# A change to a kernel

A Trainium2 kernel in raw Bass. Each change is traced through the code before it is run; then its result is given, and at the end why.

## The inputs

From the reference program:

~~~python
kernel_name = 'mk_flamingo_gated_d2_seqx_r8_1dc51c'
~~~

The reference program's inputs, by name, type and shape:

~~~text
x: float32 [4, 256, 128]
ctx_1024: float32 [4, 256, 128]
g_xattn: float32 [2]
g_ffn: float32 [2]
L0_xattn_Wq: float32 [128, 128]
L0_xattn_Wk: float32 [128, 128]
L0_xattn_Wv: float32 [128, 128]
L0_xattn_gru_wih: float32 [384, 128]
L0_xattn_gru_whh: float32 [384, 128]
L0_xattn_gru_bih: float32 [384]
L0_xattn_gru_bhh: float32 [384]
L0_xattn_slot_norm_w: float32 [128]
L0_xattn_input_norm_w: float32 [128]
L0_ffn_gate_w: float32 [8, 128]
L0_ffn_We: float32 [8, 128, 128]
L1_xattn_Wq: float32 [128, 64]
L1_xattn_bq: float32 [64]
L1_xattn_Wk: float32 [128, 64]
L1_xattn_bk: float32 [64]
L1_xattn_Wv: float32 [128, 64]
L1_xattn_bv: float32 [64]
L1_xattn_Wo: float32 [1024, 128]
L1_xattn_bo: float32 [128]
L1_ffn_W1: float32 [8, 128, 512]
L1_ffn_b1: float32 [8, 512]
L1_ffn_W2: float32 [8, 512, 128]
L1_ffn_b2: float32 [8, 128]
L1_ffn_Wr: float32 [128, 8]
L1_ffn_br: float32 [8]
~~~

## The kernel

This version passes the check below. Parts that the changes do not touch are left out, as marked.

~~~python
import concourse.bass as bass
from concourse import mybir
from contextlib import ExitStack
def flamingo_gated_two_layer_kernel(
    nc: bass.Bass,
    x_in: bass.AP, ctx_in: bass.AP, g_xattn: bass.AP, g_ffn: bass.AP,
    a0_Wq: bass.AP, a0_Wk: bass.AP, a0_Wv: bass.AP,
    gru_wih: bass.AP, gru_whh: bass.AP, gru_bih: bass.AP, gru_bhh: bass.AP,
    slot_norm_w: bass.AP, input_norm_w: bass.AP,
    f0_gate_w: bass.AP, f0_We: bass.AP,
    a1_Wq: bass.AP, a1_bq: bass.AP, a1_Wk: bass.AP, a1_bk: bass.AP,
    a1_Wv: bass.AP, a1_bv: bass.AP, a1_Wo: bass.AP, a1_bo: bass.AP,
# ... lines 13 to 15 left out
):
# ... lines 17 to 22 left out
    B, S, D = x_in.shape
    T = B * S
    P = 128
    NT = T // P
    HT = NT // 2
    HW = HT * P
    BH = B // 2
    MT = S // P
    G3 = 3
    NE = f0_We.shape[0]
    DH = a1_Wq.shape[1]
    NHEAD = a1_Wo.shape[0] // DH
# ... lines 35 to 38 left out
    QSCALE = float(DH) ** -0.5
    RMS_EPS, LN_EPS = 1e-6, 1e-5
    R_BIH, R_BHH, R_SW, R_IW = 0, 3, 6, 7
    NROW_A = 8
    R_BQ, R_BK, R_BV, R_B1 = 0, 1, 2, 3
    R_B2 = R_B1 + NE * NC
    R_GW = R_B2 + NE
    NROW = R_GW + NE
    x_v = x_in.rearrange("b (t p) d -> p (b t) d", p=P)
# ... lines 48 to 52 left out
    with ctx:
        def sb(name, shape, dt=f32):
            return ctx.enter_context(nc.sbuf_tensor(name, shape, dt))
        def sem(name):
            return ctx.enter_context(nc.semaphore(name))
        ident = sb("ident", [P, P])
        neg_half = sb("neg_half", [P, NT])
# ... lines 60 to 65 left out
        vec = sb("vec", [P, NROW])
# ... lines 67 to 72 left out
        bq_s = sb("bq_s", [DH, 1])
# ... lines 74 to 76 left out
        x_tok = sb("x_tok", [P, NT, D])
# ... lines 78 to 90 left out
        wq1 = sb("wq1", [P, DH])
        wk1 = sb("wk1", [P, DH])
        wv1 = sb("wv1", [P, DH])
        wv1T = sb("wv1T", [DH, D])
        wo1 = sb("wo1", [DH, NHEAD, D])
# ... lines 96 to 99 left out
        gwh = sb("gwh", [P, NE], f32r)
        gwl = sb("gwl", [P, NE], f32r)
# ... lines 102 to 108 left out
        css = sb("css", [P, NT])
        cse = sb("cse", [P, NT])
        crs = sb("crs", [P, NT])
# ... lines 112 to 130 left out
        zs = sb("zs", [P, T])
        t1 = sb("t1", [P, T])
        t2 = sb("t2", [P, T])
        nn = sb("nn", [P, T])
        xn_tok = sb("xn_tok", [P, NT, D])
        xnT = sn
        ctxT = pnT
        kT1 = nn[0:DH, :]
        qT1 = sq[0:DH, :]
# ... lines 140 to 147 stand in the diff
        m8 = sb("m8", [P, NT, 8])
        ix = sb("ix", [P, NT, 8], u32)
        ixf = sb("ixf", [P, NT, 8])
        dl = sb("dl", [P, NT])
        ed = sb("ed", [P, NT])
        den = sb("den", [P, NT])
        wa = sb("wa", [P, NT])
        wag = sb("wag", [P, NT])
        wbg = sb("wbg", [P, NT])
# ... lines 157 to 170 left out
        b2s = [sb(f"b2s{s}", [P, 1]) for s in range(2)]
        wbc = [tr, tz]
        NH = 4
        hh = [sb(f"hh{s}", [P, T], f32r) for s in range(NH)]
        hl = [sb(f"hl{s}", [P, T], f32r) for s in range(NH)]
        ygated = t2
        o_tok = upd_tok
        PS = ctx.enter_context(nc.psum_tensor("PS", [P, 8, 512], f32))
        SC = PS[:, 0:4, :].rearrange("p (h b) c -> p h b c", h=2)
# ... lines 180 to 186 stand in the diff
        rows_clear, id_clear, id_ready, consts = sem("rows_clear"), sem("id_clear"), sem("id_ready"), sem("consts")
        stored = sem("stored")
        vecA_ps, vecA_ready = sem("vecA_ps"), sem("vecA_ready")
        vecT, vec_ready, tg_ready, bias_ready = sem("vecT"), sem("vec_ready"), sem("tg_ready"), sem("bias_ready")
        we0_high, we0_ready, bias_added = sem("we0_high"), sem("we0_ready"), sem("bias_added")
        gw_high = sem("gw_high")
        slotsT_ps, gw_split, xh_ready, xl_ready = (sem(n) for n in ("slotsT_ps", "gw_split", "xh_ready", "xl_ready"))
        mq_ps, mq_ready, wT_ps, wT_ready, gxw_ps, gxw_ready = (sem(n) for n in (
            "mq_ps", "mq_ready", "wT_ps", "wT_ready", "gxw_ps", "gxw_ready"))
        css_ready, cse_ready, crs_ready, pn_ready = sem("css_ready"), sem("cse_ready"), sem("crs_ready"), sem("pn_ready")
        pnT_ps, pnT_ready, kq_ps, kq_ready = sem("pnT_ps"), sem("pnT_ready"), sem("kq_ps"), sem("kq_ready")
        wos_step, gT1_ps, gT1_ready = sem("wos_step"), sem("gT1_ps"), sem("gT1_ready")
        wv1T_ps, wv1T_ready, wvo_ps, wvo_ready = sem("wv1T_ps"), sem("wv1T_ready"), sem("wvo_ps"), sem("wvo_ready")
        ctxT_ps, ctxT_ready, kT1_ps, kT1_ready = sem("ctxT_ps"), sem("ctxT_ready"), sem("kT1_ps"), sem("kT1_ready")
        vo1_ps, vo1_ready, ob_ps, ob_ready = sem("vo1_ps"), sem("vo1_ready"), sem("ob_ps"), sem("ob_ready")
        ln_var = [sem(f"ln_var{k}") for k in range(4)]
        ln_rstd = [sem(f"ln_rstd{k}") for k in range(4)]
        ln_norm = [sem(f"ln_norm{k}") for k in range(4)]
        ln_back = [sem(f"ln_back{k}") for k in range(4)]
        ln_out = [sem(f"ln_out{k}") for k in range(4)]
        slots_ready, sq_ready, ms_ps, mse_ready, rst_ready, rb_ps, sn_ready = (sem(n) for n in (
            "slots_ready", "sq_ready", "ms_ps", "mse_ready", "rst_ready", "rb_ps", "sn_ready"))
        score_ps, max_ready, exp_ready, pv_ready, upd_ps, upd_tok_ready, updT_ps, updT_ready = (sem(n) for n in (
            "score_ps", "max_ready", "exp_ready", "pv_ready", "upd_ps", "upd_tok_ready", "updT_ps", "updT_ready"))
        gr_ps, gn_ps, gz_ps, tr_ready, tz_ready, cand_in, cand_ready = (sem(n) for n in (
            "gr_ps", "gn_ps", "gz_ps", "tr_ready", "tz_ready", "cand_in", "cand_ready"))
        ghn_ps, cand_state = sem("ghn_ps"), sem("cand_state")
        hn_ready, zg_ready = sem("hn_ready"), sem("zg_ready")
# ... lines 215 to 221 stand in the diff
            "mask_ready", "lg1_ps", "sh_ready", "ex_ready", "gw1_ready"))
        w_high, w_ready, w1_ps, hh_ready, gelu_ready, hl_ready, h_used, w1_ready, w2_high, y1_gated, y1_added = (sem(n) for n in (
            "w_high", "w_ready", "w1_ps", "hh_ready", "gelu_ready", "hl_ready", "h_used", "w1_ready", "w2_high", "y1_gated", "y1_added"))
        oT_ps, o_ready = sem("oT_ps"), sem("o_ready")
        block = ctx.enter_context(nc.Block())
        def cols(h):
            return slice(h * HW, (h + 1) * HW)
        def tiles(h):
            return slice(h * HT, (h + 1) * HT)
# ... lines 231 to 238 left out
            (R_IW, 1, row(input_norm_w)),
        ]
        row_loads = [
            (R_BQ, 1, row(a1_bq), DH),
            (R_BK, 1, row(a1_bk), DH),
            (R_BV, 1, row(a1_bv), DH),
            (R_B1, NE * NC, f1_b1.rearrange("e (c d) -> (e c) d", d=P), P),
            (R_B2, NE, f1_b2, P),
            (R_GW, NE, f0_gate_w, P),
# ... lines 248 to 254 stand in the diff
            for r, n, src in row_loads_a:
                sp.dma_start(rows_a[r:r + n, :], src).then_inc(ld_rows_a, 16)
            sp.dma_start(whh[:, :, :], gru_whh.rearrange("(g p) d -> p g d", p=P)).then_inc(ld_gru, 16)
            sp.dma_start(wih[:, :, :], gru_wih.rearrange("(g p) d -> p g d", p=P)).then_inc(ld_gru, 16)
            sp.dma_start(wv0[:, :], a0_Wv).then_inc(ld_wv0, 16)
            sp.dma_start(we0[:, :, :], f0_We.rearrange("e d m -> d e m")).then_inc(ld_f0, 16)
            sp.dma_start(wr1[:, :], f1_Wr).then_inc(ld_f0, 16)
            sp.wait_ge(rows_clear, 1)
            for r, n, src, w in row_loads:
                sp.dma_start(rows[r:r + n, 0:w], src).then_inc(ld_rows, 16)
            sp.dma_start(g_raw[:, 0:2], g_xattn.partition_broadcast(P)).then_inc(ld_gate, 16)
            sp.dma_start(g_raw[:, 2:4], g_ffn.partition_broadcast(P)).then_inc(ld_gate, 16)
            sp.dma_start(br_bc[:, :], f1_br.partition_broadcast(P)).then_inc(ld_bc, 16)
            sp.dma_start(bo_bc[:, :], a1_bo.partition_broadcast(P)).then_inc(ld_bc, 16)
            sp.dma_start(wo1[:, :, :], a1_Wo.rearrange("(n p) d -> p n d", p=DH)).then_inc(ld_a1, 16)
            for dst, src in ((wq1, a1_Wq), (wk1, a1_Wk), (wv1, a1_Wv)):
                sp.dma_start(dst[:, :], src).then_inc(ld_a1, 16)
            for s in range(2):
                sp.dma_start(w1r[s][:, :], W1_v[:, s, :]).then_inc(ld_ffn[s], 16)
                sp.dma_start(w2r[s][:, :, :], W2_v[:, s, :, :]).then_inc(ld_ffn[s], 16)
            sp.wait_ge(gT1_ready, 1)
            sp.dma_start(gates_dram, gT1[:, :]).then_inc(gates_stored, 16)
            sp.wait_ge(gates_stored, 16)
            for s in range(2):
                sp.dma_start(wbc[s][:, :], gates_dram[s, :].partition_broadcast(P)).then_inc(ld_gates[s], 16)
            with sp.Fori(1, NE // 2) as i:
                for s in range(2):
                    sp.wait_ge(w_ready, 4 * i + 2 * s - 2)
                    sp.dma_start(w1r[s][:, :], W1_v[:, bass.ds(2 * i + s, 1), :]).then_inc(ld_ffn[s], 16)
                    sp.dma_start(w2r[s][:, :, :], W2_v[:, bass.ds(2 * i + s, 1), :, :]).then_inc(ld_ffn[s], 16)
                    sp.wait_ge(y1_gated, 4 * i + 2 * s - 2)
                    sp.dma_start(wbc[s][:, :], gates_dram[bass.ds(2 * i + s, 1), :].rearrange("a t -> (a t)")
                                 .partition_broadcast(P)).then_inc(ld_gates[s], 16)
            for h in range(2):
                sp.wait_ge(o_ready, h + 1)
                sp.dma_start(out_v[:, tiles(h), :], o_tok[:, tiles(h), :]).then_inc(stored, 16)
            sp.wait_ge(stored, 32)
        @block.gpsimd
        def _(pool):
# ... lines 294 to 296 left out
            pool.memset(inv_d[:, :], 1.0 / D)
            pool.memset(neg_half[:, :], -0.5).then_inc(consts, 1)
            pool.wait_ge(id_clear, 1)
            pool.affine_select(out=ident[:, :], in_=ident[:, :], compare_op=ALU.not_equal, fill=1.0,
                               base=0, pattern=[[-1, P]], channel_multiplier=1).then_inc(id_ready, 1)
            pool.iota(iota8[:, :], pattern=[[1, NE]], base=0, channel_multiplier=0,
                      allow_small_or_imprecise_dtypes=True).then_inc(consts, 1)
            pool.wait_ge(consts, 2)
            for h in range(2):
# ... lines 306 to 313 stand in the diff
                                   ALU.pow).then_inc(rst_ready, 1)
            slot_rstd(1, 0)
            pool.wait_ge(ld_f0, 32)
            pool.tensor_copy(we0h[:, :, :], we0[:, :, :]).then_inc(we0_high, 1)
            pool.tensor_copy(wrh[:, :], wr1[:, :]).then_inc(we0_high, 1)
            pool.wait_ge(we0_high, 2)
            pool.tensor_tensor(we0l[:, :, :], we0[:, :, :], we0h[:, :, :].bitcast(f32), ALU.subtract).then_inc(we0_ready, 1)
            pool.tensor_tensor(wrl[:, :], wr1[:, :], wrh[:, :].bitcast(f32), ALU.subtract).then_inc(we0_ready, 1)
            def slot_trip(it):
# ... lines 323 to 327 left out
            while n > 1:
                n //= 2
                k += 1
                pool.tensor_tensor(wo1[:, 0:n, :], wo1[:, 0:n, :], wo1[:, n:2 * n, :], ALU.add).then_inc(wos_step, 1)
# ... lines 332 to 335 left out
            def token_rstd(k, h):
                pool.wait_ge(ln_var[k], h + 1)
                pool.tensor_tensor(rs[:, k, tiles(h)], ve[:, k, tiles(h)], neg_half[:, 0:HT],
                                   ALU.pow).then_inc(ln_rstd[k], 1)
            def split_weights(i, s, first):
# ... lines 341 to 344 left out
                pool.tensor_tensor(w1h[s][:, :], w1r[s][:, :], ones[:, :].to_broadcast([P, HID]), ALU.mult).then_inc(w_high, 1)
                pool.tensor_copy(b1s[s][:, :], vec[:, bass.ds(R_B1 + NC * (2 * i + s), NC)]).then_inc(w_high, 1)
                pool.wait_ge(w_high, 2 * (2 * i + s) + 2)
                pool.tensor_tensor(w1l[s][:, :], w1r[s][:, :], w1h[s][:, :].bitcast(f32), ALU.subtract).then_inc(w1_ready, 1)
                if not first:
                    pool.wait_ge(h_used, NC * (2 * i + s - 1))
                    pool.wait_ge(y1_gated, 2 * (2 * i + s - 1))
                pool.tensor_tensor(w2h[s][:, :, :], w2r[s][:, :, :],
                                   ones[:, :].rearrange("p (a b) -> p a b", a=1).to_broadcast([P, NC, D]), ALU.mult).then_inc(w2_high, 1)
                pool.tensor_copy(b2s[s][:, :], vec[:, bass.ds(R_B2 + 2 * i + s, 1)]).then_inc(w2_high, 1)
                pool.wait_ge(w2_high, 2 * (2 * i + s) + 2)
                pool.tensor_tensor(w2l[s][:, :, :], w2r[s][:, :, :], w2h[s][:, :, :].bitcast(f32), ALU.subtract).then_inc(w_ready, 2)
            def add_experts(t):
                k = t % 2
# ... lines 359 to 368 stand in the diff
            split_weights(0, 0, True)
            for t in range(NT):
                add_experts(t)
                if t == HT + 1:
                    token_rstd(2, 0)
            token_rstd(2, 1)
            split_weights(0, 1, True)
            token_rstd(3, 0)
            token_rstd(3, 1)
            with pool.Fori(1, NE // 2) as i:
                for s in range(2):
                    split_weights(i, s, False)
        @block.scalar
        def _(act):
            act.wait_ge(ld_c, 16)
# ... lines 384 to 390 stand in the diff
            act.activation(sq[:, cols(0)], slots[:, cols(0)], ACT.Square).then_inc(sq_ready, 1)
            act.wait_ge(pnT_ps, 1)
            act.activation(pnT[:, cols(0)], PS[:, 1, :], ACT.Copy).then_inc(pnT_ready, 1)
            act.wait_ge(ln_back[0], 2)
            act.activation(slots[:, cols(1)], PS[:, 2, :], ACT.Copy).then_inc(slots_ready, 1)
            act.wait_ge(pnT_ps, 2)
            act.activation(pnT[:, cols(1)], PS[:, 3, :], ACT.Copy).then_inc(pnT_ready, 1)
            act.wait_ge(vecA_ready, 1)
            for h, bank in ((0, HN_), (1, R_)):
# ... lines 400 to 408 left out
            def slot_exp(n, h, b):
                act.wait_ge(max_ready, 2 * n - 1 + b)
                for m in range(MT):
                    t = h * HT + b * MT + m
# ... lines 413 to 419 left out
            def copy_updates(n, h, b):
                c = slice(h * HW + b * S, h * HW + (b + 1) * S)
# ... lines 422 to 433 left out
            def candidate_tanh(n, h):
                act.wait_ge(cand_in, n)
                act.activation(nn[:, cols(h)], t2[:, cols(h)], ACT.Tanh,
                               bias=vec_a[:, R_BIH + 2:R_BIH + 3]).then_inc(cand_ready, 1)
            act.wait_ge(ld_gate, 32)
# ... lines 439 to 473 left out
            act.activation(vec[:, :], PS[:, 7, 0:NROW], ACT.Copy).then_inc(vec_ready, 1)
            act.wait_ge(wv1T_ps, 1)
            act.activation(wv1T[:, :], PS[0:DH, 6, 0:D], ACT.Copy).then_inc(wv1T_ready, 1)
            act.wait_ge(vec_ready, 1)
            act.activation(gwh[:, :], vec[:, R_GW:R_GW + NE], ACT.Copy).then_inc(gw_high, 1)
            act.wait_ge(wvo_ps, 1)
            act.activation(wvo[:, :], PS[:, 7, 0:D], ACT.Copy).then_inc(wvo_ready, 1)
            for h in range(2):
                act.wait_ge(kT1_ps, h + 1)
                act.activation(kT1[:, cols(h)], PS[0:DH, 4 + h, :], ACT.Identity,
                               bias=vec[0:DH, R_BK:R_BK + 1]).then_inc(kT1_ready, 1)
# ... lines 485 to 492 left out
            for t in range(NT):
                act.wait_ge(y0_ps, 2 * t + 2)
                if t >= 2:
                    act.wait_ge(y0_pair, t - 1)
# ... lines 497 to 499 left out
                last.then_inc(ys_ready, 1)
            def norm_columns(h):
                act.wait_ge(ln_back[2], h + 1)
                act.activation(xnT[:, cols(h)], PS[:, 2 * h + 1, :], ACT.Copy).then_inc(ln_out[2], 1)
            def queries(h):
                act.wait_ge(q1_ps, h + 1)
                act.activation(qT1[:, cols(h)], PS[0:DH, 2 * h, :], ACT.Identity, scale=QSCALE,
                               bias=bq_s[:, 0:1]).then_inc(q1_ready, 1)
            def exp1(h, b):
                act.wait_ge(max1_ready, BH * h + b + 1)
                for m in range(MT):
                    t = h * HT + b * MT + m
                    last = act.activation(E[:, t, :], SC[:, h, b, m * S:(m + 1) * S],
                                          ACT.Exp, bias=neg_max[:, t:t + 1], accum_out=row_sum[:, t:t + 1])
                last.then_inc(exp1_ready, 1)
            def weights_to_keys(h, b):
                act.wait_ge(pT1_ps, BH * h + b + 1)
                act.activation(pT1[:, :, h * HW + b * S:h * HW + (b + 1) * S],
                               SC[:, h, b, :].rearrange("p (m q) -> p m q", m=MT), ACT.Copy).then_inc(pT1_ready, 1)
# ... lines 519 to 529 stand in the diff
            weights_to_keys(1, 1)
            norm_high(3, 0)
            norm_high(3, 1)
            def expert_pair(i, first):
                for u in range(2 * NC):
                    s, c = u // NC, u % NC
                    n = 2 * NC * i + u + 1
                    if first and u == 2:
                        act.wait_ge(sh_ready, 1)
# ... lines 539 to 549 left out
        def _(dve):
            steps = [0]
            def link(ins):
                steps[0] += 1
                ins.then_inc(dve_step, 1)
                dve.wait_ge(dve_step, steps[0])
            def ln_stats(k, h):
                for j in range(HT):
                    last = dve.bn_stats(st[:, k, h * HT + j, :], x_tok[:, h * HT + j, :])
                link(last)
                for j in range(HT):
                    last = dve.bn_aggr(mv[:, k, h * HT + j, :], st[:, k, h * HT + j, :])
                link(last)
                dve.tensor_scalar_add(ve[:, k, tiles(h)], mv[:, k, tiles(h), 1], LN_EPS).then_inc(ln_var[k], 1)
            def ln_normalise(k, h):
                dve.wait_ge(ln_rstd[k], h + 1)
                for j in range(HT):
                    t = h * HT + j
                    last = dve.tensor_scalar(xn_tok[:, t, :], x_tok[:, t, :], mv[:, k, t, 0:1], rs[:, k, t:t + 1],
                                             ALU.subtract, ALU.mult)
                last.then_inc(ln_norm[k], 1)
            def norm_low(k, h, n):
# ... lines 572 to 583 stand in the diff
            dve.wait_ge(vecA_ready, 1)
# ... lines 585 to 592 stand in the diff
            link(dve.tensor_tensor(b_sum[:, :], vec_a[:, R_BIH:R_BIH + 2], vec_a[:, R_BHH:R_BHH + 2], ALU.add))
            dve.tensor_scalar_mul(b_hn[:, :], vec_a[:, R_BHH + 2:R_BHH + 3], 0.5)
            dve.tensor_scalar_mul(b_gate[:, :], b_sum[:, :], 0.5).then_inc(bias_ready, 1)
            def slot_ms(n, h):
                dve.wait_ge(ms_ps, n)
                dve.tensor_scalar_add(mse[:, tiles(h)], SC[:, h, 0, 0:HT], RMS_EPS).then_inc(mse_ready, 1)
            def slot_norm(n, h):
                dve.wait_ge(rb_ps, n)
                dve.tensor_tensor(sn[:, cols(h)], SC[:, h, 1, :], slots[:, cols(h)], ALU.mult).then_inc(sn_ready, 1)
# ... lines 602 to 604 left out
            def slot_trip(it, first=False):
# ... lines 606 to 610 left out
                def batch(h, b):
                    return slice(h * HT + b * MT, h * HT + (b + 1) * MT)
                def slot_max(n, h, b):
                    dve.wait_ge(score_ps, 2 * n - 1 + b)
                    dve.tensor_reduce(neg_max[:, batch(h, b)], SC[:, h, b, :].rearrange("p (m k) -> p m k", m=MT),
                                      AX_X, ALU.max, negate=True).then_inc(max_ready, 1)
                def slot_values(n, h, b):
# ... lines 618 to 622 left out
                    dve.tensor_tensor(pv[:, t, 0:D], pn_tok[:, t, :], inv.to_broadcast([P, MT, D]),
                                      ALU.mult).then_inc(pv_ready, 1)
                def scale_updates(n, h, b):
                    t = batch(h, b)
                    dve.wait_ge(upd_ps, 2 * n - 1 + b)
                    u = SC[:, h, b, 0:MT * (D + 1)].rearrange("p (t c) -> p t c", c=D + 1)
                    loop_link(dve.tensor_scalar_add(su[:, t].rearrange("p (t a) -> p t a", a=1), u[:, :, D:D + 1], RMS_EPS))
                    loop_link(dve.reciprocal(siv[:, t], su[:, t]))
                    dve.tensor_tensor(upd_tok[:, t, :], u[:, :, 0:D],
                                      siv[:, t].rearrange("p (t a) -> p t a", a=1).to_broadcast([P, MT, D]),
                                      ALU.mult).then_inc(upd_tok_ready, 1)
                def candidate_state(n, h):
# ... lines 635 to 637 left out
                    ins = dve.scalar_tensor_tensor(t1[:, c], tr[:, c], 1.0, hn[:, c], ALU.add, ALU.mult)
                    ins.then_inc(cand_state, 1)
                def candidate(n, h):
# ... lines 641 to 643 left out
                    dve.tensor_tensor(t2[:, c], PS[:, XN_, :], t1[:, c], ALU.add).then_inc(cand_in, 1)
                def keep_slots(n, h):
                    c = cols(h)
                    dve.wait_ge(zg_ready, n)
                    loop_link(dve.tensor_tensor(zs[:, c], zg[:, c], slots[:, c], ALU.mult))
                def new_slots(n, h):
                    c = cols(h)
                    dve.wait_ge(cand_ready, n)
                    loop_link(dve.scalar_tensor_tensor(t1[:, c], zg[:, c], 1.0, nn[:, c], ALU.subtract, ALU.mult))
                    dve.tensor_tensor(slots[:, c], zs[:, c], t1[:, c], ALU.subtract).then_inc(slots_ready, 1)
# ... lines 654 to 676 left out
                slot_ms(a + 2, 0)
                keep_slots(b, 1)
                new_slots(b, 1)
                assert k[0] == LOOP_STEPS
            slot_trip(0, True)
            with dve.Fori(1, ITERS) as it:
                slot_trip(it)
            dve.wait_ge(tg_ready, 1)
            for h in range(2):
# ... lines 686 to 709 stand in the diff
            dve.wait_ge(lg0_ps, 1)
            link(dve.tensor_copy(lg[:, :, :], PS[:, 0, 0:NT * NE].rearrange("p (t e) -> p t e", t=NT)))
            for t in range(NT):
                last = dve.max(m8[:, t, :], lg[:, t, :])
            link(last)
            dve.tensor_tensor(dl[:, :], m8[:, :, 1], m8[:, :, 0], ALU.subtract).then_inc(dl_ready, 1)
            for t in range(NT):
                last = dve.max_index(ix[:, t, :], m8[:, t, :], lg[:, t, :])
            link(last)
            link(dve.tensor_copy(ixf[:, :, :], ix[:, :, :]))
# ... lines 720 to 722 left out
            link(dve.tensor_scalar_add(den[:, :], ed[:, :], 1.0))
            link(dve.reciprocal(wa[:, :], den[:, :]))
            link(dve.tensor_scalar(wag[:, :], wa[:, :], tg[:, 2:3], None, ALU.mult))
            link(dve.tensor_tensor(wbg[:, :], ed[:, :], wag[:, :], ALU.mult))
            dve.tensor_tensor(q1[:, :, :], q1[:, :, :], over_experts(wag[:, :]), ALU.mult)
            link(dve.tensor_tensor(q2[:, :, :], q2[:, :, :], over_experts(wbg[:, :]), ALU.mult))
            gw0_ins = dve.tensor_tensor(gw0[:, :, :], q1[:, :, :], q2[:, :, :], ALU.add)
            gw0_ins.then_inc(gw0_ready, 1)
            dve.wait_ge(gw0_ready, 1)
            def first_experts(t):
                dve.wait_ge(y0_ps, 2 * t + 1)
                y = [PS[:, 4 + 2 * (t % 2), e * D:(e + 1) * D] for e in range(HT)]
                w = [gw0[:, t, e:e + 1] for e in range(HT)]
                dve.scalar_tensor_tensor(x_tok[:, t, :], y[0], w[0], x_tok[:, t, :], ALU.mult, ALU.add).then_inc(y0_sum, 1)
                dve.tensor_scalar(odd_acc[:, t, :], y[1], w[1], None, ALU.mult).then_inc(y0_sum, 1)
                dve.wait_ge(y0_sum, 3 * t + 1)
                dve.scalar_tensor_tensor(x_tok[:, t, :], y[2], w[2], x_tok[:, t, :], ALU.mult, ALU.add).then_inc(y0_sum, 1)
# ... lines 740 to 762 stand in the diff
                t = h * HT + b * MT
                dve.tensor_reduce(neg_max[:, t:t + MT], SC[:, h, b, :].rearrange("p (m k) -> p m k", m=MT),
                                  AX_X, ALU.max, negate=True).then_inc(max1_ready, 1)
# ... lines 766 to 789 stand in the diff
                link(dve.tensor_tensor(lg[:, :, :], PS[:, 4, 0:NT * NE].rearrange("p (t e) -> p t e", t=NT),
                                       br_bc[:, :].rearrange("p (a e) -> p a e", a=1).to_broadcast([P, NT, NE]), ALU.add))
                for t in range(NT):
                    last = dve.max(m8[:, t, :], lg[:, t, :])
                link(last)
                dve.tensor_tensor(q2[:, :, :], lg[:, :, :], m8[:, :, 0:1].to_broadcast([P, NT, NE]),
                                  ALU.subtract).then_inc(sh_ready, 1)
                dve.tensor_tensor(gw1[:, :, :], lg[:, :, :], m8[:, :, 1:2].to_broadcast([P, NT, NE]),
                                  ALU.is_ge).then_inc(mask_ready, 1)
            def gates1():
                dve.wait_ge(ex_ready, 1)
                dve.wait_ge(mask_ready, 1)
                link(dve.tensor_tensor(q1[:, :, :], q1[:, :, :], gw1[:, :, :], ALU.mult))
                link(dve.reduce_sum(den[:, :], q1[:, :, :], AX_X))
                link(dve.reciprocal(wa[:, :], den[:, :]))
                link(dve.tensor_scalar(wag[:, :], wa[:, :], tg[:, 3:4], None, ALU.mult))
                dve.tensor_tensor(gw1[:, :, :], q1[:, :, :], over_experts(wag[:, :]), ALU.mult).then_inc(gw1_ready, 1)
            def gate_output(n, s, h, first=False):
                y = PS[:, 4 + 2 * s + h, :]
                dst = acc if first else ygated
                dve.scalar_tensor_tensor(dst[:, cols(h)], y, b2s[s][:, 0:1], wbc[s][:, cols(h)],
                                         ALU.add, ALU.mult).then_inc(y1_gated, 1)
                if not first:
                    dve.wait_ge(y1_gated, 2 * n - 1 + h)
                    dve.tensor_tensor(acc[:, cols(h)], acc[:, cols(h)], ygated[:, cols(h)],
                                      ALU.add).then_inc(y1_added, 1)
            def expert_pair(i, first):
                for u in range(2 * NC):
# ... lines 818 to 827 left out
                    dve.tensor_tensor(hl[u % NH][:, :], PS[:, 2 * (u % 2):2 * (u % 2) + 2, :].rearrange("p a b -> p (a b)"),
                                      hh[u % NH][:, :].bitcast(f32), ALU.subtract).then_inc(hl_ready, 1)
# ... lines 830 to 841 left out
            for h in range(2):
                dve.wait_ge(oT_ps, h + 1)
                dve.tensor_tensor(o_tok[:, tiles(h), :], tiled(PS[:, h, :]), x_tok[:, tiles(h), :],
                                  ALU.add).then_inc(o_ready, 1)
        @block.tensor
        def _(pe):
# ... lines 848 to 859 left out
            def context_to_columns(h):
                pe.wait_ge(pn_ready, h + 1)
                transposes(PS[:, 2 * h + 1, :], lambda t: pn_tok[:, t, :], h).then_inc(pnT_ps, 1)
# ... lines 863 to 870 left out
            def slot_ms(n, h):
                pe.wait_ge(sq_ready, n)
                for j in range(HT):
                    t = h * HT + j
                    last = pe.matmul(SC[:, h, 0, j:j + 1], sq[:, t * P:(t + 1) * P], inv_d[:, :], start=True, stop=True)
                last.then_inc(ms_ps, 1)
            def slot_rstd_rows(n, h):
                pe.wait_ge(rst_ready, n)
                for j in range(HT):
# ... lines 880 to 892 stand in the diff
            pe.wait_ge(ld_gru, 32)
            gru_transposes(Z_, wih)
            gru_transposes(XN_, whh)
            def slot_scores(n, h, b):
                pe.wait_ge(sn_ready, n)
                for m in range(MT):
                    t = h * HT + b * MT + m
                    last = pe.matmul(SC[:, h, b, m * S:(m + 1) * S], kqT[:, t * P:(t + 1) * P],
                                     sn[:, h * HW + b * S:h * HW + (b + 1) * S], start=True, stop=True)
                last.then_inc(score_ps, 1)
            def slot_updates(n, h, b):
                pe.wait_ge(pv_ready, 2 * n - 1 + b)
                for kt in range(MT):
                    for m in range(MT):
                        t = h * HT + b * MT + m
                        last = pe.matmul(SC[:, h, b, kt * (D + 1):(kt + 1) * (D + 1)],
                                         E[:, t, kt * P:(kt + 1) * P], pv[:, t, :],
                                         start=(m == 0), stop=(m == MT - 1))
                last.then_inc(upd_ps, 1)
            def updates_to_columns(n, h, b):
                pe.wait_ge(upd_tok_ready, 2 * n - 1 + b)
                for m in range(MT):
                    last = pe.transpose(SC[:, h, b, m * P:(m + 1) * P], upd_tok[:, h * HT + b * MT + m, :], ident[:, :])
# ... lines 916 to 986 left out
            pe.wait_ge(ld_c, 16)
# ... lines 988 to 992 left out
            pe.wait_ge(ld_rows, 16 * len(row_loads))
# ... lines 994 to 996 left out
            pe.transpose(PS[0:DH, 6, 0:D], wv1[:, :], ident[:, :]).then_inc(wv1T_ps, 1)
# ... lines 998 to 1000 left out
            def keys1(h):
                pe.wait_ge(ctxT_ready, h + 1)
                pe.matmul(PS[0:DH, 4 + h, :], wk1[:, :], ctxT[:, cols(h)], start=True, stop=True).then_inc(kT1_ps, 1)
# ... lines 1004 to 1009 left out
            def tokens_to_columns(k, h):
                pe.wait_ge(ln_norm[k], h + 1)
                transposes(PS[:, 2 * h + 1, :], lambda t: xn_tok[:, t, :], h).then_inc(ln_back[k], 1)
# ... lines 1013 to 1018 left out
            slots_to_tokens(0)
            pe.wait_ge(vec_ready, 1)
            pe.wait_ge(wv1T_ready, 1)
            pe.wait_ge(wos_step, 4)
            pe.matmul(PS[:, 7, 0:D], wv1T[:, :], wo1[:, 0, :], start=True, stop=True).then_inc(wvo_ps, 1)
            pe.matmul(PS[:, 6, 0:D], vec[0:DH, R_BV:R_BV + 1].to_broadcast([DH, P]), wo1[:, 0, :],
                      start=True, stop=True).then_inc(ob_ps, 1)
            keys1(0)
            slots_to_tokens(1)
# ... lines 1028 to 1037 stand in the diff
                for j in range(HT):
                    t = h * HT + j
                    c = slice(t * P, (t + 1) * P)
                    last = exact_product(PS[:, 0, t * NE:(t + 1) * NE], (xh[:, c], xl[:, c]), (gwh[:, :], gwl[:, :]))
            last.then_inc(lg0_ps, 1)
            def experts0(t):
                c = slice(t * P, (t + 1) * P)
                for g in range(2):
                    if t >= 2:
                        pe.wait_ge(ys_ready if g else y0_odd, t - 1)
# ... lines 1048 to 1057 left out
            def queries(h):
                pe.wait_ge(ln_out[2], h + 1)
                pe.matmul(PS[0:DH, 2 * h, :], wq1[:, :], xnT[:, cols(h)], start=True, stop=True).then_inc(q1_ps, 1)
            def scores1(h, b):
                pe.wait_ge(q1_ready, h + 1)
                for m in range(MT):
                    t = h * HT + b * MT + m
                    last = pe.matmul(SC[:, h, b, m * S:(m + 1) * S], qT1[:, t * P:(t + 1) * P],
                                     kT1[:, h * HW + b * S:h * HW + (b + 1) * S], start=True, stop=True)
                last.then_inc(s1_ps, 1)
            def weights_to_keys(h, b):
                pe.wait_ge(exp1_ready, BH * h + b + 1)
                for m in range(MT):
                    for j in range(MT):
# ... lines 1072 to 1102 stand in the diff
                for t in range(NT):
                    c = slice(t * P, (t + 1) * P)
                    last = exact_product(PS[:, 4, t * NE:(t + 1) * NE], (xh[:, c], xl[:, c]), (wrh[:, :], wrl[:, :]))
                last.then_inc(lg1_ps, 1)
            def gate_columns():
                pe.wait_ge(gw1_ready, 1)
                for t in range(NT):
                    last = pe.transpose(PS[0:NE, 6 + t // HT, (t % HT) * P:(t % HT + 1) * P], gw1[:, t, :], ident[:, :])
                last.then_inc(gT1_ps, 1)
            def up(i, u):
                s, c = (u // NC) % 2, u % NC
                k = slice(c * P, (c + 1) * P)
# ... lines 1115 to 1185 left out
~~~

## The check

Each version is built for the chip and then run in the instruction-level simulator with its race detector on. The run must end, and the outputs must be finite and agree with the reference within bounds. A version can fail by a data race, a semaphore race, a deadlock, NaN or inf, wrong values, a read of memory that it has not written, or a refusal by the build. The simulator fills memory that was never written with NaN and refuses most reads of bytes that still belong to an earlier tile. The race detector takes semaphore waits and drains, with what follows from them, as order. Queue order serves between TensorE's matmuls and transposes, except in the row-tile case below; on another engine it does not order a compute instruction's write after an earlier compute instruction's read, whatever the distance. It also counts as data races, when nothing orders them, two engines on one PSUM bank and 32-partition quadrant, reads included; two matmuls from different row tiles of one tiling mode into one bank and quadrant; and two Pool instructions in which different Q7 cores both read or both write the same 16 partitions, the cores being counted from each operand's start partition. A wait on an engine's compute instruction covers its earlier compute instructions. Most reads of SBUF or PSUM bytes last written under another tensor's name are refused, padding included.

## Change 1, to the kernel above

~~~diff
--- before.py
+++ after.py
@@ -140,8 +140,8 @@
         vo1 = updT[:, :].rearrange("p (t d) -> p t d", t=NT)
         pT1 = hn_zg
         ys = kqT[:, :].rearrange("p (r e d) -> p r e d", r=2, e=HT)
-        ypair = zs[:, 0:HW].rearrange("p (r e d) -> p r e d", r=2, e=2)
-        ysum = zs[:, HW:HW + 2 * P].rearrange("p (r d) -> p r d", r=2)
+        ypair = t2[:, 0:HW].rearrange("p (r e d) -> p r e d", r=2, e=2)
+        ysum = zs[:, :].rearrange("p (t d) -> p t d", t=NT)
         acc = t1
         odd_acc = sb("odd_acc", [P, NT, D])
         lg = sb("lg", [P, NT, NE])
@@ -180,7 +180,7 @@
         R_, Z_, XN_, HN_ = 4, 5, 6, 7
         gates_dram = nc.dram_tensor("gates_dram", [NE, T], f32, kind="Internal").ap()
         ld_wv0 = sem("ld_wv0")
-        ld_x, ld_c, ld_rows, ld_gate = sem("ld_x"), sem("ld_c"), sem("ld_rows"), sem("ld_gate")
+        ld_x, ld_c, ld_rows, ld_gate = [sem("ld_x0"), sem("ld_x1")], sem("ld_c"), sem("ld_rows"), sem("ld_gate")
         ld_qkv0, ld_gru, ld_a1, ld_f0 = sem("ld_qkv0"), sem("ld_gru"), sem("ld_a1"), sem("ld_f0")
         ld_ffn = [sem("ld_ffn0"), sem("ld_ffn1")]
         ld_rows_a, ld_bc, ld_gates, gates_stored = sem("ld_rows_a"), sem("ld_bc"), [sem("ld_gates0"), sem("ld_gates1")], sem("gates_stored")
@@ -215,7 +215,7 @@
         dve_step, dve_loop = sem("dve_step"), sem("dve_loop")
         lg0_ps, dl_ready, ed_ready, gw0_ready, y0_ps, y0_read, y0_sum = (sem(n) for n in (
             "lg0_ps", "dl_ready", "ed_ready", "gw0_ready", "y0_ps", "y0_read", "y0_sum"))
-        ys_ready, y0_pair, y0_four, y0_odd, y0_rest = (sem(n) for n in ("ys_ready", "y0_pair", "y0_four", "y0_odd", "y0_rest"))
+        ys_ready, y0_pair, y0_four, y0_odd = (sem(n) for n in ("ys_ready", "y0_pair", "y0_four", "y0_odd"))
         q1_ps, q1_ready, s1_ps, max1_ready, exp1_ready, inv1_ready, pT1_ps, pT1_ready, o1_ps = (sem(n) for n in (
             "q1_ps", "q1_ready", "s1_ps", "max1_ready", "exp1_ready", "inv1_ready", "pT1_ps", "pT1_ready", "o1_ps"))
         mask_ready, lg1_ps, sh_ready, ex_ready, gw1_ready = (sem(n) for n in (
@@ -248,7 +248,8 @@
         ]
         @block.sync
         def _(sp):
-            sp.dma_start(x_tok[:, :, :], x_v).then_inc(ld_x, 16)
+            for h in range(2):
+                sp.dma_start(x_tok[:, tiles(h), :], x_v[:, tiles(h), :]).then_inc(ld_x[h], 16)
             sp.dma_start(c_tok[:, :, :], ctx_v).then_inc(ld_c, 16)
             sp.dma_start(wk0[:, :], a0_Wk).then_inc(ld_qkv0, 16)
             sp.dma_start(wq0[:, :], a0_Wq).then_inc(ld_qkv0, 16)
@@ -306,8 +307,9 @@
                 pool.wait_ge(ln_var[0], h + 1)
                 pool.tensor_tensor(rs[:, 0, tiles(h)], ve[:, 0, tiles(h)], neg_half[:, 0:HT],
                                    ALU.pow).then_inc(ln_rstd[0], 1)
-            pool.wait_ge(cse_ready, 1)
-            pool.tensor_tensor(crs[:, :], cse[:, :], neg_half[:, :], ALU.pow).then_inc(crs_ready, 1)
+            for h in range(2):
+                pool.wait_ge(cse_ready, h + 1)
+                pool.tensor_tensor(crs[:, tiles(h)], cse[:, tiles(h)], neg_half[:, 0:HT], ALU.pow).then_inc(crs_ready, 1)
             def slot_rstd(n, h):
                 pool.wait_ge(mse_ready, n)
                 pool.tensor_tensor(rst[:, tiles(h)], mse[:, tiles(h)], neg_half[:, 0:HT],
@@ -359,10 +361,7 @@
                 pool.wait_ge(ys_ready, t + 1)
                 pool.tensor_tensor(ypair[:, k, :, :], ys[:, k, 0:2, :], ys[:, k, 2:4, :], ALU.add).then_inc(y0_pair, 1)
                 pool.wait_ge(y0_pair, t + 1)
-                pool.tensor_tensor(ysum[:, k, :], ypair[:, k, 0, :], ypair[:, k, 1, :], ALU.add).then_inc(y0_four, 1)
-                pool.wait_ge(y0_four, t + 1)
-                pool.wait_ge(y0_odd, t + 1)
-                pool.tensor_tensor(odd_acc[:, t, :], odd_acc[:, t, :], ysum[:, k, :], ALU.add).then_inc(y0_rest, 1)
+                pool.tensor_tensor(ysum[:, t, :], ypair[:, k, 0, :], ypair[:, k, 1, :], ALU.add).then_inc(y0_four, 1)
             token_rstd(1, 0)
             token_rstd(1, 1)
             pool.wait_ge(vec_ready, 1)
@@ -384,7 +383,8 @@
             for t in range(NT):
                 last = act.activation(updT[:, t * P:(t + 1) * P], c_tok[:, t, :], ACT.Square,
                                       accum_out=css[:, t:t + 1])
-            last.then_inc(css_ready, 1)
+                if t % HT == HT - 1:
+                    last.then_inc(css_ready, 1)
             act.wait_ge(ln_back[0], 1)
             act.activation(slots[:, cols(0)], PS[:, 0, :], ACT.Copy).then_inc(slots_ready, 1)
             act.wait_ge(slots_ready, 1)
@@ -519,11 +519,11 @@
             norm_columns(0)
             queries(0)
             exp1(0, 0)
+            norm_columns(1)
             exp1(0, 1)
             weights_to_keys(0, 0)
-            norm_columns(1)
+            queries(1)
             weights_to_keys(0, 1)
-            queries(1)
             exp1(1, 0)
             exp1(1, 1)
             weights_to_keys(1, 0)
@@ -572,12 +572,17 @@
                 dve.wait_ge(xh_ready, n)
                 dve.tensor_tensor(xl[:, cols(h)], PS[:, 2 * h + 1, :], xh[:, cols(h)].bitcast(f32),
                                   ALU.subtract).then_inc(xl_ready, 1)
-            dve.wait_ge(ld_x, 16)
+            dve.wait_ge(ld_x[0], 16)
             ln_stats(0, 0)
+            dve.wait_ge(ld_x[1], 16)
             ln_stats(0, 1)
+            def context_ms(h):
+                dve.wait_ge(css_ready, h + 1)
+                dve.tensor_scalar(cse[:, tiles(h)], css[:, tiles(h)], 1.0 / D, RMS_EPS,
+                                  ALU.mult, ALU.add).then_inc(cse_ready, 1)
+            context_ms(0)
             ln_normalise(0, 0)
-            dve.wait_ge(css_ready, 1)
-            dve.tensor_scalar(cse[:, :], css[:, :], 1.0 / D, RMS_EPS, ALU.mult, ALU.add).then_inc(cse_ready, 1)
+            context_ms(1)
             ln_normalise(0, 1)
             dve.wait_ge(vecA_ps, 1)
             dve.tensor_copy(vec_a[:, :], PS[:, HN_, 0:NROW_A]).then_inc(vecA_ready, 1)
@@ -585,8 +590,8 @@
             dve.wait_ge(mq_ps, 1)
             dve.tensor_scalar(mq[:, :], PS[:, R_, 0:D], vec_a[:, R_IW:R_IW + 1], SCALE,
                               ALU.mult, ALU.mult).then_inc(mq_ready, 1)
-            dve.wait_ge(crs_ready, 1)
             for h in range(2):
+                dve.wait_ge(crs_ready, h + 1)
                 dve.tensor_tensor(pn_tok[:, tiles(h), :], c_tok[:, tiles(h), :],
                                   crs[:, tiles(h)].rearrange("p (t a) -> p t a", a=1).to_broadcast([P, HT, D]),
                                   ALU.mult).then_inc(pn_ready, 1)
@@ -686,24 +691,25 @@
                 dve.wait_ge(slotsT_ps, h + 1)
                 link(dve.scalar_tensor_tensor(x_tok[:, tiles(h), :], tiled(PS[:, 2 * h, :]), tg[:, 0:1],
                                               x_tok[:, tiles(h), :], ALU.mult, ALU.add))
+                if h == 1:
+                    ln_normalise(1, 0)
                 ln_stats(1, h)
+            ln_normalise(1, 1)
+            dve.wait_ge(gw_high, 1)
+            dve.tensor_scalar_mul(bq_s[:, :], vec[0:DH, R_BQ:R_BQ + 1], QSCALE)
+            dve.tensor_tensor(gwl[:, :], vec[:, R_GW:R_GW + NE], gwh[:, :].bitcast(f32), ALU.subtract).then_inc(gw_split, 1)
             dve.wait_ge(ob_ps, 1)
             dve.wait_ge(ld_bc, 32)
             link(dve.tensor_tensor(bias_row[:, :], PS[:, 6, 0:D], bo_bc[:, :], ALU.add))
             dve.tensor_scalar(out_bias[:, :], bias_row[:, :], tg[:, 1:2], None, ALU.mult).then_inc(ob_ready, 1)
-            ln_normalise(1, 0)
-            ln_normalise(1, 1)
-            dve.wait_ge(gw_high, 1)
-            dve.tensor_scalar_mul(bq_s[:, :], vec[0:DH, R_BQ:R_BQ + 1], QSCALE)
-            dve.tensor_tensor(gwl[:, :], vec[:, R_GW:R_GW + NE], gwh[:, :].bitcast(f32), ALU.subtract).then_inc(gw_split, 1)
+            norm_low(1, 0, 1)
+            norm_low(1, 1, 2)
             for h in range(2):
                 dve.wait_ge(vo1_ps, h + 1)
                 dve.wait_ge(ob_ready, 1)
                 dve.scalar_tensor_tensor(vo1[:, tiles(h), :], tiled(PS[:, 7 - h, :]), tg[:, 1:2],
                                          out_bias[:, :].rearrange("p (a d) -> p a d", a=1).to_broadcast([P, HT, D]),
                                          ALU.mult, ALU.add).then_inc(vo1_ready, 1)
-            norm_low(1, 0, 1)
-            norm_low(1, 1, 2)
             def over_experts(ap):
                 return ap.rearrange("p (t a) -> p t a", a=1).to_broadcast([P, NT, NE])
             iota_t = iota8[:, :].rearrange("p (a e) -> p a e", a=1).to_broadcast([P, NT, NE])
@@ -740,23 +746,26 @@
                 dve.wait_ge(y0_sum, 3 * t + 2)
                 dve.scalar_tensor_tensor(odd_acc[:, t, :], y[3], w[3], odd_acc[:, t, :], ALU.mult, ALU.add).then_inc(y0_odd, 1)
             def other_experts(t):
-                dve.wait_ge(y0_rest, t + 1)
-                dve.wait_ge(y0_sum, 3 * t + 3)
-                return dve.tensor_tensor(x_tok[:, t, :], x_tok[:, t, :], odd_acc[:, t, :], ALU.add)
-            for t in range(HT + 1):
-                first_experts(t)
-                if t > 0:
-                    last = other_experts(t - 1)
-            link(last)
+                two = slice(t, t + 2)
+                dve.wait_ge(y0_odd, t + 2)
+                dve.wait_ge(y0_sum, 3 * t + 6)
+                link(dve.tensor_tensor(x_tok[:, two, :], x_tok[:, two, :], odd_acc[:, two, :], ALU.add))
+                dve.wait_ge(y0_four, t + 2)
+                return dve.tensor_tensor(x_tok[:, two, :], x_tok[:, two, :], ysum[:, two, :], ALU.add)
+            first_experts(0)
+            first_experts(1)
+            first_experts(2)
+            other_experts(0)
+            first_experts(3)
+            first_experts(4)
+            link(other_experts(2))
             ln_stats(2, 0)
-            first_experts(HT + 1)
-            other_experts(HT)
-            first_experts(HT + 2)
+            first_experts(5)
+            first_experts(6)
+            other_experts(4)
             ln_normalise(2, 0)
-            other_experts(HT + 1)
-            first_experts(HT + 3)
-            other_experts(HT + 2)
-            link(other_experts(HT + 3))
+            first_experts(7)
+            link(other_experts(6))
             ln_stats(2, 1)
             def max1(h, b):
                 dve.wait_ge(s1_ps, BH * h + b + 1)
@@ -766,24 +775,24 @@
             def add_attention(h):
                 dve.wait_ge(exp1_ready, BH * (h + 1))
                 link(dve.reciprocal(row_inv[:, tiles(h)], row_sum[:, tiles(h)]))
-                dve.wait_ge(o1_ps, h + 1)
+                dve.wait_ge(o1_ps, BH * (h + 1))
                 for j in range(HT):
                     t = h * HT + j
                     last = dve.scalar_tensor_tensor(x_tok[:, t, :], PS[:, 4 + h, j * P:(j + 1) * P], row_inv[:, t:t + 1],
                                                     x_tok[:, t, :], ALU.mult, ALU.add)
                 link(last)
+            ln_normalise(2, 1)
             max1(0, 0)
             max1(0, 1)
-            ln_normalise(2, 1)
+            max1(1, 0)
+            max1(1, 1)
             add_attention(0)
             ln_stats(3, 0)
-            max1(1, 0)
-            max1(1, 1)
-            ln_normalise(3, 0)
-            norm_low(3, 0, 3)
             add_attention(1)
             ln_stats(3, 1)
+            ln_normalise(3, 0)
             ln_normalise(3, 1)
+            norm_low(3, 0, 3)
             norm_low(3, 1, 4)
             def routing():
                 dve.wait_ge(lg1_ps, 1)
@@ -880,13 +889,12 @@
                     t = h * HT + j
                     last = pe.transpose(SC[:, h, 1, j * P:(j + 1) * P], rst[:, t:t + 1].to_broadcast([P, P]), ident[:, :])
                 last.then_inc(rb_ps, 1)
-            pe.wait_ge(vecA_ready, 1)
             slots_to_columns(0)
             slots_to_columns(1)
             context_to_columns(0)
             slot_ms(1, 0)
+            context_to_columns(1)
             slot_keys(0, HN_)
-            context_to_columns(1)
             pe.wait_ge(pnT_ready, 1)
             slot_rstd_rows(1, 0)
             slot_keys(1, R_)
@@ -1028,10 +1036,10 @@
             keys1(1)
             pe.wait_ge(wvo_ready, 1)
             values1(0)
+            tokens_to_columns(1, 0)
+            tokens_to_columns(1, 1)
             pe.wait_ge(ob_ready, 1)
             values1(1)
-            tokens_to_columns(1, 0)
-            tokens_to_columns(1, 1)
             pe.wait_ge(gw_split, 1)
             for h in range(2):
                 pe.wait_ge(xl_ready, h + 1)
@@ -1072,31 +1080,32 @@
                         last = pe.transpose(SC[:, h, b, (m * MT + j) * P:(m * MT + j + 1) * P],
                                             E[:, h * HT + b * MT + j, m * P:(m + 1) * P], ident[:, :])
                 last.then_inc(pT1_ps, 1)
-            def attend(h):
-                for b in range(BH):
-                    pe.wait_ge(pT1_ready, BH * h + b + 1)
-                    for j in range(MT):
-                        t = h * HT + b * MT + j
-                        for m in range(MT):
-                            last = pe.matmul(PS[:, 4 + h, (b * MT + j) * P:(b * MT + j + 1) * P],
-                                             pT1[:, m, t * P:(t + 1) * P], vo1[:, h * HT + b * MT + m, :],
-                                             start=(m == 0), stop=(m == MT - 1))
+            def attend(h, b):
+                pe.wait_ge(pT1_ready, BH * h + b + 1)
+                for j in range(MT):
+                    t = h * HT + b * MT + j
+                    for m in range(MT):
+                        last = pe.matmul(PS[:, 4 + h, (b * MT + j) * P:(b * MT + j + 1) * P],
+                                         pT1[:, m, t * P:(t + 1) * P], vo1[:, h * HT + b * MT + m, :],
+                                         start=(m == 0), stop=(m == MT - 1))
                 last.then_inc(o1_ps, 1)
             tokens_to_columns(2, 0)
             queries(0)
             scores1(0, 0)
             scores1(0, 1)
+            tokens_to_columns(2, 1)
             weights_to_keys(0, 0)
+            queries(1)
             weights_to_keys(0, 1)
-            tokens_to_columns(2, 1)
-            queries(1)
-            attend(0)
             scores1(1, 0)
             scores1(1, 1)
+            attend(0, 0)
             weights_to_keys(1, 0)
+            attend(0, 1)
             weights_to_keys(1, 1)
+            attend(1, 0)
+            attend(1, 1)
             tokens_to_columns(3, 0)
-            attend(1)
             tokens_to_columns(3, 1)
             def router_logits():
                 pe.wait_ge(xl_ready, 4)
~~~

### Trace

1. The hunks in order.
 - `ypair` moves from `zs` to `t2[:, 0:HW]`; `ysum` becomes all of `zs`, one 128-column slot per tile.
 - `ld_x` becomes two semaphores; `y0_rest` goes.
 - sync loads `x_tok` in halves.
 - Pool computes `crs` in halves.
 - `add_experts` loses its `odd_acc` add and two waits.
 - ACT raises `css_ready` twice.
 - ACT's attention order: `norm_columns(1)` and `queries(1)` move earlier.
 - DVE: `context_ms(h)`, and a `crs_ready` wait per half.
 - DVE: `ln_normalise(1, *)` moves ahead of the `out_bias` work, and `norm_low(1, *)` ahead of the `vo1` work.
 - DVE: `other_experts` takes tile pairs; attention and norm 3 are reordered; `o1_ps` now counts per batch.
 - PE: the `vecA_ready` wait goes, `context_to_columns(1)` and `tokens_to_columns(1, *)` move up, and `attend` is split by batch.

2. Shapes. T = 1024, NT = 8, HT = 4, HW = 512, MT = 2, BH = 2. `ypair` holds 2·2·128 = 512 columns and `ysum` 8·128 = 1024, so both fit. They are views of existing tensors, so the names stay `t2` and `zs`, and no space is added.

3. Does Pool's first `ypair` write overtake an old reader of `t2`? The printed reader is `candidate_tanh` on ACT. Pool waits on `ys_ready`, which ACT raises after every tanh. The last `zs` read, in `new_slots` on DVE, precedes `gw_split`, which PE awaits before the experts. `ygated = t2` is written by DVE only after `wait_ge(y0_four, 8)`, which covers Pool's last `ypair` read.

4. Without the `y0_four` wait, is the reuse of `ypair[k]` ordered on Pool? Trip 0 writes slot 0, waits `y0_pair` 1, then reads slot 0 into `ysum[0]`. Trip 1 writes slot 1 and waits `y0_pair` 2. That increment belongs to an instruction after the slot-0 read, so it covers the read. Trip 2 then writes slot 0. Trip 7 writes slot 1 after trip 6's wait for `y0_pair` 7, which covers trip 5's read. All these Pool operands start at partition 0, so each Q7 core keeps to its own 16 partitions, as the Trainium skill's GPSIMD reference describes.

5. `other_experts(0)` waits `y0_odd` 2 and `y0_sum` 6. Three `y0_sum` increments per tile make 6 after tiles 0 and 1. The first add is linked; the second waits `y0_four` 2, and `ysum` 0 and 1 have landed. `other_experts(4)` needs 6, 18 and 6; `other_experts(6)` needs 8, 24 and 8. The unlinked second add of `other_experts(0)` is covered by `link(other_experts(2))` before `ln_stats(2, 0)`, and that of `other_experts(4)` by `link(other_experts(6))`. All eight tiles are added once.

6. Can this phase lock? Pool's `token_rstd(2, 0)` follows `add_experts(5)` and needs `ln_var[2]` 1. DVE gives that after `other_experts(2)`, which needs `y0_four` 4, an earlier Pool trip. `other_experts(4)` needs `add_experts(5)`, which stands before `token_rstd`. PE's tile 6 needs `y0_odd` 5 and `ys_ready` 5, both available from tile 4. No cycle appears.

7. The start. DVE takes tiles 0–3 after `ld_x[0]` and 4–7 after `ld_x[1]`, each with its own semaphore and full 16. ACT raises `css_ready` at t = 3 and t = 7, and waits only for `ld_c` first. `cse` halves pair with `cse_ready` 1 and 2, and `crs` halves with `crs_ready` 1 and 2. Pool has waited on `consts` before it reads `neg_half`.

8. What did the removed `vecA_ready` wait guard? DVE copies `vec_a` from bank 7. `slots_to_columns` is followed by `context_to_columns(0)`, which waits `pn_ready` 1. DVE raises that after the copy and after the `mq` read of bank 4, so it covers both before `slot_keys(0, HN_)` writes bank 7. `context_to_columns(1)` takes bank 3. ACT has read no bank before its `slots` and `pnT` copies, and DVE's reads up to then touched banks 7 and 4.

9. The norm 1 move. `ln_normalise(1, 0)` needs Pool's `token_rstd(1, 0)`, fed by h = 0's `ln_var[1]`. PE's `tokens_to_columns(1, *)` then needs only those norms. `ob_ps` is issued earlier on PE, so DVE reaches `ob_ready` and PE reaches `values1(1)`. Both `keys1` calls waited `ctxT_ready` before banks 1 and 3 are rewritten.

10. Is there a loss of order on banks 6 and 7? DVE reads them in the `vo1` operation (`PS[:, 7 - h, :]`). Formerly `norm_low(1, 1)` came after, so `xl_ready` 2 covered those reads. Now `norm_low` comes first and `xl_ready` does not. `experts0(1)` on PE writes banks 6 and 7 (DVE reads bank 6 as `4 + 2 * (t % 2)`), and its printed waits apply only for `t >= 2`. The printed waits alone leave this pair open. `vo1_ready` is incremented on the DVE operation, and no printed line waits on it. The body of `experts0` and the lines after it are left out, so its wait may stand there; the shown lines prove no race.

11. Attention on PE. `scores1(0, 0)` uses bank 0 after `q1_ready` 1, and `scores1(0, 1)` bank 1 after `ln_out[2]` 1. `tokens_to_columns(2, 1)` uses bank 3. `weights_to_keys(0, 0)` uses bank 0 after `exp1_ready` 1. `queries(1)` uses bank 2. `weights_to_keys(0, 1)` uses bank 1 after `exp1_ready` 2. `scores1(1, *)` uses banks 2 and 3 after `ln_out[2]` 2 and `q1_ready` 2. `attend` uses bank 4, then bank 5. `tokens_to_columns(3, *)` takes banks 1 and 3 after `pT1_ready` 4. Each bank's reader is awaited.

12. A cycle there? ACT's `exp1(0, 0)` needs `max1_ready` 1; DVE does `ln_normalise(2, 1)` first, and its statistics depend on no attention work. ACT's `queries(1)` follows `weights_to_keys(0, 0)`, as on PE. `attend(0, 1)` follows `weights_to_keys(1, 0)`, which needs `exp1_ready` 3 and so `max1(1, 0)`, placed before `add_attention(0)` on DVE. The `o1_ps` thresholds 2 and 4 match four increments, and DVE reads bank 4 only after both of its `attend` calls.

13. Norm 3. `ln_normalise(3, 0)` overwrites `xn_tok` tiles read by `tokens_to_columns(2, 0)`, covered by `s1_ps`; the second half is covered by `o1_ps`. `norm_low(3, 0, 3)` waits for ACT's `xh_ready` 3 from bank 1, and PE writes only bank 3 meanwhile.

14. Weighing. Every count, slot and printed order closes except step 10. There the purpose-made `vo1_ready` has its likely consumer in left-out PE lines before the expert matmuls. If it is absent, the first failure would be a PSUM data race on banks 6 and 7. The riskiest new access closed by printed lines is the `ypair` reuse, closed by `pool.wait_ge(y0_pair, t + 1)`. The forecast is a pass, with that reserve.

Verdict before the run: it passes the check (chance of passing: 71 in 100).

### Result

The version passed the check.

## Why change 1 passed

A near version failed with a semaphore race:

~~~text
SemaphoreRace: DVE (I-684) waits for semaphore $101 ld_x >= 16, which can be met by SP (I-52) (incremented it to 16) and also by SP (I-53) (incremented it to 32): on hardware the wait may pass after either.
~~~

From that version to this one:

~~~diff
--- before.py
+++ after.py
@@ -181,5 +181,5 @@
         gates_dram = nc.dram_tensor("gates_dram", [NE, T], f32, kind="Internal").ap()
         ld_wv0 = sem("ld_wv0")
-        ld_x, ld_c, ld_rows, ld_gate = sem("ld_x"), sem("ld_c"), sem("ld_rows"), sem("ld_gate")
+        ld_x, ld_c, ld_rows, ld_gate = [sem("ld_x0"), sem("ld_x1")], sem("ld_c"), sem("ld_rows"), sem("ld_gate")
         ld_qkv0, ld_gru, ld_a1, ld_f0 = sem("ld_qkv0"), sem("ld_gru"), sem("ld_a1"), sem("ld_f0")
         ld_ffn = [sem("ld_ffn0"), sem("ld_ffn1")]
@@ -250,5 +250,5 @@
         def _(sp):
             for h in range(2):
-                sp.dma_start(x_tok[:, tiles(h), :], x_v[:, tiles(h), :]).then_inc(ld_x, 16)
+                sp.dma_start(x_tok[:, tiles(h), :], x_v[:, tiles(h), :]).then_inc(ld_x[h], 16)
             sp.dma_start(c_tok[:, :, :], ctx_v).then_inc(ld_c, 16)
             sp.dma_start(wk0[:, :], a0_Wk).then_inc(ld_qkv0, 16)
@@ -573,7 +573,7 @@
                 dve.tensor_tensor(xl[:, cols(h)], PS[:, 2 * h + 1, :], xh[:, cols(h)].bitcast(f32),
                                   ALU.subtract).then_inc(xl_ready, 1)
-            dve.wait_ge(ld_x, 16)
+            dve.wait_ge(ld_x[0], 16)
             ln_stats(0, 0)
-            dve.wait_ge(ld_x, 32)
+            dve.wait_ge(ld_x[1], 16)
             ln_stats(0, 1)
             def context_ms(h):
~~~

The easiest place to break was the `x_tok` load, now two DMAs from one queue with a DVE wait between their uses. `ln_stats(0, 0)` must not start before tiles 0 to 3 have landed. `sp.dma_start(x_tok[:, tiles(h), :], x_v[:, tiles(h), :]).then_inc(ld_x[h], 16)` gives each half its own semaphore. `dve.wait_ge(ld_x[0], 16)` and `dve.wait_ge(ld_x[1], 16)` can therefore each be met by one DMA only.

The near version sent both halves to a single `ld_x` and waited for 16, then 32. Its message names the DVE wait I-684 for `ld_x >= 16`, which SP I-52 or SP I-53 could meet. No wait makes the first DMA finish before the second is issued.

The message states the checker's rule. The Trainium skill's DMA page gives the chip's side: a DMA's engines finish independently, so two in flight on one semaphore can mix their increments and reach 16 before either half is complete. Stale `x_tok` on a chip is not run.

The expert rework also holds. `other_experts(t)` waits for `y0_odd` t + 2, `y0_sum` 3t + 6 and `y0_four` t + 2, which are the counts after tile t + 1. `ypair` slots are reused only after a later `y0_pair` increment.

The trace in hindsight. The forecast was right. Step 7 decided it, with "each with its own semaphore and full 16"; it named the protection but not the shared-count race that it prevents. Recounted: `y0_sum` reaches 6, 18 and 24 after two, six and eight tiles; `o1_ps` gets four increments against waits of 2 and 4; `attend(0, 1)` follows a wait for `exp1_ready` 3. Step 10 left open the DVE reads of banks 7 and 6 for `vo1` against the second expert tile, whose waits are left out. The pass settles that the checker finds them ordered; `vo1_ready` as the order is likely. Steps 8 and 9 also lean on left-out bodies such as `slots_to_columns` and the context transposes.

To carry over. When one DMA is split into parts that a consumer awaits separately, check that each part increments its own semaphore, unless each later part is ordered after the earlier part's increment or after the wait for it: on a shared one, a wait below the full total can otherwise be met by the other part.
